# Pairing whole feature rows into one two-row VectorE multiply in the pairwise-interaction kernel

A Trainium2 kernel in raw Bass, reviewed for correctness before it was run.

## The reference

~~~python
import numpy as np
import jax
import jax.numpy as jnp
def _softmax(x, axis=-1):
    return jax.nn.softmax(x, axis=axis)
def _gelu(x):
    return jax.nn.gelu(x, approximate=True)
def _silu(x):
    return jax.nn.silu(x)
def _sigmoid(x):
    return jax.nn.sigmoid(x)
def _layernorm(x, axis=-1, eps=1e-05):
    m = jnp.mean(x, axis=axis, keepdims=True)
    v = jnp.var(x, axis=axis, keepdims=True)
    return (x - m) / jnp.sqrt(v + eps)
def _scatter_add(tgt, idx, src, axis=0):
    return tgt.at[idx].add(src)
def _segment_sum(src, seg, n):
    return jax.ops.segment_sum(src, seg, n)
kernel_name = 'mk_rec_standalone_d1_rec_r8_e301df'
def setup_inputs(seed: int=0):
    np.random.seed(seed)
    _w = jnp.asarray
    def _rec_inputs():
        import jax
        import jax.numpy as jnp
        _rk = jax.random.key(seed)
        r_x = -0.000392918 + 0.999932 * jax.random.normal(jax.random.fold_in(_rk, 1), (2048, 32, 64), jnp.float32)
        return r_x
    r_x = _rec_inputs()
    def _L0_rec_setup():
        import jax, jax.numpy as jnp
        import numpy as np
        B, F, E = (1024, 32, 64)
        key = jax.random.key(seed)
        k1, k2 = jax.random.split(key)
        x = jax.random.normal(k1, (B, F, E), dtype=jnp.float32)
        W = jax.random.normal(k2, (E, E), dtype=jnp.float32) * (1.0 / np.sqrt(E))
        return {'x': x, 'W': W}
    _L0_rec_all = _L0_rec_setup()
    _L0_rec_in = {k: v for k, v in _L0_rec_all.items() if k in ('W',)}
    del _L0_rec_all
    return {'r_x': r_x, 'L0_rec_W': _L0_rec_in['W']}
def reference(r_x, L0_rec_W):
    import jax
    import jax.numpy as jnp
    def _L0_rec_ref(x, W):
        import jax, jax.numpy as jnp
        import numpy as np
        B, F, E = (1024, 32, 64)
        f = x.shape[1]
        i_idx, j_idx = jnp.triu_indices(f, k=1)
        xw = jnp.einsum('bfe,ed->bfd', x, W)
        return xw[:, i_idx, :] * x[:, j_idx, :]
    y = _L0_rec_ref(r_x, L0_rec_W)
    return y
_drawn_inputs = setup_inputs
def setup_inputs(seed=0):
    import zlib
    import numpy as np
    out = dict(_drawn_inputs(seed))
    spreads = {}
    factors = {}
    for name, (base, spread) in spreads.items():
        noise = np.random.default_rng([zlib.crc32(name.encode()), seed]).standard_normal(out[name].shape)
        drawn = base * np.exp(spread * noise) if base else spread * noise
        out[name] = jnp.asarray(drawn.astype(out[name].dtype))
    for name, factor in factors.items():
        out[name] = (out[name] * factor).astype(out[name].dtype)
    return out
~~~

## The kernel before

This version passed the check below.

~~~python
from contextlib import ExitStack
import concourse.bass as bass
from concourse import mybir
ALU = mybir.AluOpType
F32 = mybir.dt.float32
LANES = 128
ROWS = 4
XBUFS = 2
GROUP = 8
FIRST = 4
CUTS = (0, 165, 330, 496)
CHUNKS = len(CUTS) - 1
ALIGN = 256
def pair_pieces(F):
    chunks = [[] for _ in range(CHUNKS)]
    at = 0
    for i in range(F - 1):
        j = i + 1
        while j < F:
            c = next(c for c in range(CHUNKS) if at < CUTS[c + 1])
            n = min(F - j, CUTS[c + 1] - at)
            chunks[c].append((i, j, n, at - CUTS[c]))
            at += n
            j += n
    return chunks
def pairwise_interaction_kernel(nc: bass.Bass, x: bass.AP, W: bass.AP, out: bass.AP):
    B, F, E = x.shape
    PAIRS = F * (F - 1) // 2
    TILES = B // LANES
    LOADS = TILES // ROWS
    GROUPS = F // GROUP
    PAIRED = GROUP // 2
    SLOT = max(CUTS[c + 1] - CUTS[c] for c in range(CHUNKS))
    chunks = pair_pieces(F)
    assert B % (LANES * ROWS) == 0 and CUTS[-1] == PAIRS
    assert 2 * E == LANES and F % GROUP == 0 and GROUP == 2 * FIRST and PAIRED * LANES == 512
    x_loads = x.rearrange("(g p r) f e -> g p r f e", p=LANES, r=ROWS)
    out_tiles = out.rearrange("(g p r) q e -> g r p (q e)", p=LANES, r=ROWS)
    with ExitStack() as ctx:
        def sb(name, shape):
            return ctx.enter_context(nc.sbuf_tensor(name, shape, F32))
        def psum(name, shape):
            return ctx.enter_context(nc.psum_tensor(name, shape, F32))
        def sem(name):
            return ctx.enter_context(nc.semaphore(name))
        skew = -(-nc.sbuf_base // 32) * 32 % ALIGN
        if skew:
            sb("skew", [LANES, (ALIGN - skew) // 4])
        x_sb = [sb(f"x_sb{n}", [LANES, ROWS, F, E]) for n in range(XBUFS)]
        xw_first = [sb(f"xw_first{n}", [LANES, GROUP, E]) for n in range(2)]
        xw_rest = sb("xw_rest", [LANES, F - GROUP, E])
        out_ring = [sb(f"out_ring{n}", [LANES, SLOT * E]) for n in range(CHUNKS)]
        W_sb = sb("W_sb", [LANES, E])
        identity = sb("identity", [LANES, LANES])
        xT_sb = [sb(f"xT_sb{n}", [LANES, PAIRED, LANES]) for n in range(2)]
        xwT_sb = [sb(f"xwT_sb{n}", [LANES, PAIRED, LANES]) for n in range(2)]
        xT_ps = [psum(f"xT_ps{n}", [LANES, PAIRED, LANES]) for n in range(2)]
        xwT_ps = [[psum(f"xwT_ps{n}_{odd}", [LANES, PAIRED, LANES]) for odd in range(2)] for n in range(2)]
        xw_ps = [psum(f"xw_ps{n}", [LANES, GROUP, E]) for n in range(2)]
        W_landed = sem("W_landed")
        identity_zeroed = sem("identity_zeroed")
        identity_ready = sem("identity_ready")
        x_landed = [[sem(f"x_landed{n}_{r}") for r in range(ROWS if n == 0 else 1)] for n in range(LOADS)]
        transposed = sem("transposed")
        xT_copied = sem("xT_copied")
        first_projected = sem("first_projected")
        projected = [sem(f"projected{odd}") for odd in range(2)]
        xwT_copied = sem("xwT_copied")
        turned_back = sem("turned_back")
        xw_copied = sem("xw_copied")
        chunk_ready = sem("chunk_ready")
        stored = [sem(f"stored{n}") for n in range(CHUNKS)]
        block = ctx.enter_context(nc.Block())
        @block.gpsimd
        def _(pool):
            nc.gpsimd.memset(identity[:], 0.0).then_inc(identity_zeroed, 1)
            pool.wait_ge(identity_zeroed, 1)
            nc.gpsimd.affine_select(out=identity[:], in_=identity[:], compare_op=ALU.not_equal, fill=1.0,
                                    base=0, pattern=[[-1, LANES]], channel_multiplier=1).then_inc(identity_ready, 1)
        @block.sync
        def _(sp):
            for r in range(ROWS):
                sp.dma_start(x_sb[0][:, r], x_loads[0, :, r]).then_inc(x_landed[0][r], 16)
            for g in range(1, XBUFS):
                sp.dma_start(x_sb[g][:], x_loads[g]).then_inc(x_landed[g][0], 16)
            for t in range(TILES):
                g, r = divmod(t, ROWS)
                for c in range(CHUNKS):
                    sp.wait_ge(chunk_ready, t * CHUNKS + c + 1)
                    q0, q1 = CUTS[c], CUTS[c + 1]
                    sp.dma_start(out_tiles[g, r, :, q0 * E:q1 * E],
                                 out_ring[c][:, 0:(q1 - q0) * E]).then_inc(stored[c], 16)
            for slot in range(CHUNKS):
                sp.wait_ge(stored[slot], 16 * TILES)
        groups = [(t, g) for t in range(TILES) for g in range(GROUPS)][1:]
        def xw_of(t, g):
            return xw_first[t % 2][:] if g == 0 else xw_rest[:, (g - 1) * GROUP:g * GROUP, :]
        @block.tensor
        def _(pe):
            def transpose_pairs(t, f, n, to):
                load, r = divmod(t, ROWS)
                buf = load % XBUFS
                if f == 0 and r < len(x_landed[load]):
                    pe.wait_ge(x_landed[load][r], 16)
                for m in range(n):
                    two = x_sb[buf][:, r, f + 2 * m:f + 2 * m + 2, :].rearrange("p f e -> p (f e)")
                    last = nc.tensor.transpose(to[:, m, :], two, identity[:])
                last.then_inc(transposed, 1)
            def project_first(half):
                pe.wait_ge(xT_copied, half + 1)
                for m in range(FIRST // 2):
                    for odd in range(2):
                        rows = slice(odd * E, (odd + 1) * E)
                        last = nc.tensor.matmul(xwT_ps[half][odd][:, m, 0:E], xT_sb[half][rows, m, :],
                                                W_sb[rows, :], start=True, stop=True)
                last.then_inc(first_projected, 1)
            def transpose_group(s):
                t, g = groups[s]
                pe.wait_ge(xT_copied, s + 1)
                transpose_pairs(t, g * GROUP, PAIRED, xT_ps[s % 2])
            def project_group(s):
                pe.wait_ge(xT_copied, s + 3)
                if s < 2:
                    pe.wait_ge(xw_copied, s + 1)
                else:
                    pe.wait_ge(xwT_copied, s - 1)
                for odd in range(2):
                    rows = slice(odd * E, (odd + 1) * E)
                    nc.tensor.matmul(xwT_ps[s % 2][odd][rows, :, :], W_sb[rows, :], xT_sb[s % 2][rows, :, :],
                                     start=True, stop=True).then_inc(projected[odd], 1)
            def turn_back_group(s):
                pe.wait_ge(xwT_copied, s + 1)
                if s >= 2:
                    pe.wait_ge(xw_copied, s + 1)
                for m in range(PAIRED):
                    two = xw_ps[s % 2][:, 2 * m:2 * m + 2, :].rearrange("p f e -> p (f e)")
                    last = nc.tensor.transpose(two, xwT_sb[s % 2][:, m, :], identity[:])
                last.then_inc(turned_back, 1)
            pe.wait_ge(identity_ready, 1)
            for half in range(2):
                transpose_pairs(0, half * FIRST, FIRST // 2, xT_ps[half])
            pe.wait_ge(W_landed, 32)
            for half in range(2):
                project_first(half)
            transpose_group(0)
            for s in range(len(groups)):
                if s + 1 < len(groups):
                    transpose_group(s + 1)
                project_group(s)
                if s > 0:
                    turn_back_group(s - 1)
            turn_back_group(len(groups) - 1)
        @block.scalar
        def _(act):
            def copy_first(half):
                act.wait_ge(first_projected, half + 1)
                for odd in range(2):
                    last = nc.scalar.copy(xw_first[0][:, half * FIRST + odd:(half + 1) * FIRST:2, :],
                                          xwT_ps[half][odd][:, 0:FIRST // 2, 0:E])
                last.then_inc(xw_copied, 1)
            def copy_xT(s):
                act.wait_ge(transposed, s + 3)
                nc.scalar.copy(xT_sb[s % 2][:], xT_ps[s % 2][:]).then_inc(xT_copied, 1)
            def copy_xwT(s):
                for odd in range(2):
                    rows = slice(odd * E, (odd + 1) * E)
                    act.wait_ge(projected[odd], s + 1)
                    last = nc.scalar.copy(xwT_sb[s % 2][rows, :, :], xwT_ps[s % 2][odd][rows, :, :])
                last.then_inc(xwT_copied, 1)
            def copy_xw(s):
                t, g = groups[s]
                if g == 1 and t > 0:
                    act.wait_ge(chunk_ready, t * CHUNKS)
                    done, r = divmod(t - 1, ROWS)
                    if r == ROWS - 1 and done + XBUFS < LOADS:
                        act.dma_start(x_sb[done % XBUFS][:], x_loads[done + XBUFS]).then_inc(
                            x_landed[done + XBUFS][0], 16)
                act.wait_ge(turned_back, s + 1)
                nc.scalar.copy(xw_of(t, g), xw_ps[s % 2][:]).then_inc(xw_copied, 1)
            for odd in range(2):
                act.dma_start(W_sb[odd * E:(odd + 1) * E, :], W).then_inc(W_landed, 16)
            for half in range(2):
                act.wait_ge(transposed, half + 1)
                nc.scalar.copy(xT_sb[half][:, 0:FIRST // 2, :], xT_ps[half][:, 0:FIRST // 2, :]).then_inc(xT_copied, 1)
            for half in range(2):
                copy_first(half)
            copy_xT(0)
            for s in range(len(groups)):
                if s + 1 < len(groups):
                    copy_xT(s + 1)
                copy_xwT(s)
                if s > 0:
                    copy_xw(s - 1)
            copy_xw(len(groups) - 1)
        @block.vector
        def _(dve):
            for t in range(TILES):
                load, r = divmod(t, ROWS)
                buf = load % XBUFS
                for c in range(CHUNKS):
                    if t > 0:
                        dve.wait_ge(stored[c], 16 * t)
                    slot = out_ring[c][:].rearrange("p (q e) -> p q e", e=E)
                    for i, j, n, place in chunks[c]:
                        if i == 0 and r < len(x_landed[load]):
                            dve.wait_ge(x_landed[load][r], 16)
                        if j == i + 1 and t == 0 and i in (0, FIRST):
                            dve.wait_ge(xw_copied, i // FIRST + 1)
                        elif j == i + 1 and i % GROUP == 0:
                            dve.wait_ge(xw_copied, t * GROUPS + i // GROUP + 2)
                        one = xw_of(t, i // GROUP)[:, i % GROUP:i % GROUP + 1, :]
                        last = nc.vector.tensor_tensor(
                            slot[:, place:place + n, :], one.to_broadcast([LANES, n, E]),
                            x_sb[buf][:, r, j:j + n, :], ALU.mult)
                    last.then_inc(chunk_ready, 1)
def kernel(r_x, L0_rec_W):
    import numpy as _np
    import concourse.bacc as _bacc
    from concourse import mybir as _mybir
    from concourse.bass_utils import run_bass_kernel_spmd as _run
    nc = _bacc.Bacc("TRN2", target_bir_lowering=False, num_devices=1)
    arrays, args = {}, []
    for name, a in (("x", r_x), ("W", L0_rec_W)):
        a = _np.ascontiguousarray(a)
        arrays[f"in_{name}_dram"] = a
        args.append(nc.dram_tensor(f"in_{name}_dram", a.shape, _mybir.dt.from_np(a.dtype), kind="ExternalInput").ap())
    batch, features, width = arrays["in_x_dram"].shape
    out = nc.dram_tensor("out_dram", (batch, features * (features - 1) // 2, width), _mybir.dt.float32,
                         kind="ExternalOutput").ap()
    pairwise_interaction_kernel(nc, *args, out)
    r = _run(nc, [arrays], core_ids=[0])
    return r.results[0]["out_dram"]
~~~

## The change

The vector engine issues one multiply per row of the pair triangle, and each short instruction pays a fixed cost. The change joins an even row `i` with row `i + 1` into one `tensor_tensor` whose access patterns carry an extra dimension of two. Row `i + 1` is one pair shorter, so the joined instruction produces one surplus pair. The following piece overwrites that pair, and its operand comes from the next batch row, which the code now waits for.

~~~diff
--- before.py
+++ after.py
@@ -22,8 +22,22 @@
             chunks[c].append((i, j, n, at - CUTS[c]))
             at += n
             j += n
     return chunks
+def join_rows(pieces, F):
+    joined, at = [], 0
+    while at < len(pieces):
+        i, j, n, place = pieces[at]
+        both = i % 2 == 0 and j == i + 1 and at + 2 < len(pieces)
+        if both and j + n == F and pieces[at + 1][2] == n - 1:
+            joined.append((i, j, n, place, 2))
+            at += 2
+        else:
+            joined.append((i, j, n, place, 1))
+            at += 1
+    return joined
+def twice(ap, step):
+    return bass.AP(ap.tensor, ap.offset, [ap.ap[0], [step, 2], *ap.ap[1:]])
 def pairwise_interaction_kernel(nc: bass.Bass, x: bass.AP, W: bass.AP, out: bass.AP):
     B, F, E = x.shape
     PAIRS = F * (F - 1) // 2
     TILES = B // LANES
@@ -31,8 +45,9 @@
     GROUPS = F // GROUP
     PAIRED = GROUP // 2
     SLOT = max(CUTS[c + 1] - CUTS[c] for c in range(CHUNKS))
     chunks = pair_pieces(F)
+    joined_chunks = [join_rows(pieces, F) for pieces in chunks]
     assert B % (LANES * ROWS) == 0 and CUTS[-1] == PAIRS
     assert 2 * E == LANES and F % GROUP == 0 and GROUP == 2 * FIRST and PAIRED * LANES == 512
     x_loads = x.rearrange("(g p r) f e -> g p r f e", p=LANES, r=ROWS)
     out_tiles = out.rearrange("(g p r) q e -> g r p (q e)", p=LANES, r=ROWS)
@@ -200,19 +215,26 @@
                 for c in range(CHUNKS):
                     if t > 0:
                         dve.wait_ge(stored[c], 16 * t)
                     slot = out_ring[c][:].rearrange("p (q e) -> p q e", e=E)
-                    for i, j, n, place in chunks[c]:
+                    whole = r + 1 < ROWS
+                    pieces = joined_chunks[c] if whole else [(*piece, 1) for piece in chunks[c]]
+                    for i, j, n, place, rows in pieces:
                         if i == 0 and r < len(x_landed[load]):
                             dve.wait_ge(x_landed[load][r], 16)
+                            if whole and r + 1 < len(x_landed[load]):
+                                dve.wait_ge(x_landed[load][r + 1], 16)
                         if j == i + 1 and t == 0 and i in (0, FIRST):
                             dve.wait_ge(xw_copied, i // FIRST + 1)
                         elif j == i + 1 and i % GROUP == 0:
                             dve.wait_ge(xw_copied, t * GROUPS + i // GROUP + 2)
-                        one = xw_of(t, i // GROUP)[:, i % GROUP:i % GROUP + 1, :]
-                        last = nc.vector.tensor_tensor(
-                            slot[:, place:place + n, :], one.to_broadcast([LANES, n, E]),
-                            x_sb[buf][:, r, j:j + n, :], ALU.mult)
+                        one = xw_of(t, i // GROUP)[:, i % GROUP:i % GROUP + 1, :].to_broadcast([LANES, n, E])
+                        to = slot[:, place:place + n, :]
+                        xj = x_sb[buf][:, r, j:j + n, :]
+                        if rows == 1:
+                            last = nc.vector.tensor_tensor(to, one, xj, ALU.mult)
+                        else:
+                            last = nc.vector.tensor_tensor(twice(to, n * E), twice(one, E), twice(xj, E), ALU.mult)
                     last.then_inc(chunk_ready, 1)
 def kernel(r_x, L0_rec_W):
     import numpy as _np
     import concourse.bacc as _bacc
~~~

## The check

The check is the build for the chip, then a run in the instruction-level simulator with its race detector on. The run must end, and the outputs must be finite and agree with the reference within bounds. The ways it can end:

A. it passes
B. a data race: two accesses to the same memory (SBUF, PSUM or DRAM) that nothing orders, a PSUM bank conflict among them
C. a semaphore race: a wait that different increments can meet, or an increment or clear that is not ordered with a wait and can change what the wait sees
D. deadlock or hang: instructions wait on each other for ever, whether the build finds the cycle, the simulator stops, or the run times out
E. NaN or inf turns up in an output or on the way
F. wrong values: finite, but they differ from the reference by more than the check allows
G. a read of memory that was never written or still holds another tile's data, or an access out of bounds
H. the build refuses the kernel: no space, an operand or instruction that the hardware rules do not allow, or a check of the builder such as low-precision accumulation
I. the chip stops the program with an error

## The review, before the run

**Which rows are joined.** `pair_pieces` with cuts 0, 165, 330, 496 gives these chunks:
- Chunk 0 holds rows 0–4 whole and 20 pairs of row 5. Joins are 0/1 and 2/3. Row 4 stays single because `at + 2 < len(pieces)` reads 6 < 6.
- Chunk 1 starts with 6 pairs of row 5, then rows 6–12, then 5 pairs of row 13. Joins are 6/7, 8/9 and 10/11. Row 12 stays single (9 < 9).
- Chunk 2 starts with 13 pairs of row 13, then rows 14–30. Joins run from 14/15 to 28/29, and row 30 is single.

**Surplus pair.** A join at `place` writes `place` to `place + 2n - 1`, where the two rows own only `2n - 1` pairs.
- For 0/1 the surplus lands at 61, where row 2 begins.
- For 2/3 (61, n = 29) it lands at 118, where row 4 begins.
- For 28/29 (160, n = 3) it lands at 165, row 30's only place, inside the 166-pair slot.
- A join is never the last piece, so the same chunk always overwrites the surplus before `last.then_inc(chunk_ready, 1)`.

**Surplus read.** `twice(xj, E)` ends at feature F, which is `x_sb[buf][:, r + 1, 0, :]`.
- `whole = r + 1 < ROWS` keeps it inside the buffer.
- Load 0 has one semaphore per row, and the new `dve.wait_ge(x_landed[load][r + 1], 16)` covers the read.
- Later loads land whole under `x_landed[load][0]`.
- SP issues all four row loads before any wait, so no cycle arises.

**Projected rows.** `i` is even, and GROUP = 8 and FIRST = 4 are even, so rows `i` and `i + 1` share a buffer and a copied half. The waits at i = 0, 4, 8, 16 and 24 all sit on surviving first members or singles. `twice(one, E)` steps one feature row and stays within `xw_first` or `xw_rest`.

**Access patterns.** Output is [n·E, 2], [E, n], [1, E]. The broadcast operand is [E, 2], [0, n], [1, E], and x is [E, 2], [E, n], [1, E]. That is three free dimensions each, matching the three 3-D patterns the Trainium skill gives for this instruction ("DVE: scalar operands, raw-bit mode, write accounting and state across instructions"). Dim 0 stays the partition step. The largest step is 31·64 = 1984 elements. No output element is named twice by one instruction.

**Reuse in flight.**
- `out_ring[c]` is rewritten only after `dve.wait_ge(stored[c], 16 * t)`.
- `x_sb` is reloaded after `act.wait_ge(chunk_ready, t * CHUNKS)`. The surplus read stays in the same load, so it is covered.
- `xw_first` and `xw_rest` reuse is guarded by the same wait.
- `chunk_ready` still rises once per chunk, so SP's and ACT's counts hold.

**PSUM, semaphores and numerics.** The TensorE and ScalarE programs are untouched. Kept products use the same fp32 operands as before.

**Least trusted place.** The surplus write and the next piece's write hit the same 64 elements of `out_ring[c]` with no semaphore between them. The overlap occurs 13 times per tile wherever r < 3. Correct values need the later VectorE write to land last.

The Trainium skill ("VectorE: DVE Perf Modes") says the next operation normally starts after the pipe empties. It warns only of stale same-engine read-after-write. Here nothing is read back by VectorE, and the only reader is the store behind `chunk_ready`.

The old kernel already relies on in-order completion, since one increment covers a whole chunk. However, it contains no overlapping same-engine writes without a wait, so it does not show how the race detector treats such a pair. A detector that demands a semaphore for every same-engine overlap would report this one at t = 0, chunk 0, place 61. In-order write-after-write on one engine is more likely accepted, but no line of code settles it.

Chances: A 0.53, B 0.37, C 0.01, D 0.01, E 0.01, F 0.02, G 0.01, H 0.03, I 0.01.

Forecast: A.

## The result

The version failed with a data race.

~~~text
RaceCondition: Single-core race (core 0)
WRITE(out_ring0) without proper synchronization with prior op WRITE(out_ring0) which is DVE instruction #1, but this WRITE is only synchronized with DVE instructions through #0.
Prior Instruction I-1671 : DVE TensorTensor wait:S[xw_copied]>=1 out=[dt.float32@out_ring0_set:[[10624, 128], [1, 3968]]] in=[dt.float32@xw_first0_set:[[512, 128], [64, 2], [0, 31], [1, 64]], dt.float32@x_sb0_set+64:[[8192, 128], [64, 2], [1, 1984]]] op=AluOpType.mult 
Current Instruction I-1672 : DVE TensorTensor out=[dt.float32@out_ring0_set+3904:[[10624, 128], [1, 3712]]] in=[dt.float32@xw_first0_set+128:[[512, 128], [64, 2], [0, 29], [1, 64]], dt.float32@x_sb0_set+192:[[8192, 128], [64, 2], [1, 1856]]] op=AluOpType.mult 
~~~

## The repair

A later version passed the same check. Against the failing version:

~~~diff
--- before.py
+++ after.py
@@ -23,20 +23,6 @@
             at += n
             j += n
     return chunks
-def join_rows(pieces, F):
-    joined, at = [], 0
-    while at < len(pieces):
-        i, j, n, place = pieces[at]
-        both = i % 2 == 0 and j == i + 1 and at + 2 < len(pieces)
-        if both and j + n == F and pieces[at + 1][2] == n - 1:
-            joined.append((i, j, n, place, 2))
-            at += 2
-        else:
-            joined.append((i, j, n, place, 1))
-            at += 1
-    return joined
-def twice(ap, step):
-    return bass.AP(ap.tensor, ap.offset, [ap.ap[0], [step, 2], *ap.ap[1:]])
 def pairwise_interaction_kernel(nc: bass.Bass, x: bass.AP, W: bass.AP, out: bass.AP):
     B, F, E = x.shape
     PAIRS = F * (F - 1) // 2
@@ -46,7 +32,6 @@
     PAIRED = GROUP // 2
     SLOT = max(CUTS[c + 1] - CUTS[c] for c in range(CHUNKS))
     chunks = pair_pieces(F)
-    joined_chunks = [join_rows(pieces, F) for pieces in chunks]
     assert B % (LANES * ROWS) == 0 and CUTS[-1] == PAIRS
     assert 2 * E == LANES and F % GROUP == 0 and GROUP == 2 * FIRST and PAIRED * LANES == 512
     x_loads = x.rearrange("(g p r) f e -> g p r f e", p=LANES, r=ROWS)
@@ -72,7 +57,7 @@
         xT_ps = [psum(f"xT_ps{n}", [LANES, PAIRED, LANES]) for n in range(2)]
         xwT_ps = [[psum(f"xwT_ps{n}_{odd}", [LANES, PAIRED, LANES]) for odd in range(2)] for n in range(2)]
         xw_ps = [psum(f"xw_ps{n}", [LANES, GROUP, E]) for n in range(2)]
-        W_landed = sem("W_landed")
+        W_landed = [sem(f"W_landed{odd}") for odd in range(2)]
         identity_zeroed = sem("identity_zeroed")
         identity_ready = sem("identity_ready")
         x_landed = [[sem(f"x_landed{n}_{r}") for r in range(ROWS if n == 0 else 1)] for n in range(LOADS)]
@@ -96,6 +81,8 @@
         def _(sp):
             for r in range(ROWS):
                 sp.dma_start(x_sb[0][:, r], x_loads[0, :, r]).then_inc(x_landed[0][r], 16)
+                if r == 0:
+                    sp.dma_start(W_sb[E:, :], W).then_inc(W_landed[1], 16)
             for g in range(1, XBUFS):
                 sp.dma_start(x_sb[g][:], x_loads[g]).then_inc(x_landed[g][0], 16)
             for t in range(TILES):
@@ -154,7 +141,8 @@
             pe.wait_ge(identity_ready, 1)
             for half in range(2):
                 transpose_pairs(0, half * FIRST, FIRST // 2, xT_ps[half])
-            pe.wait_ge(W_landed, 32)
+            for odd in range(2):
+                pe.wait_ge(W_landed[odd], 16)
             for half in range(2):
                 project_first(half)
             transpose_group(0)
@@ -192,8 +180,7 @@
                             x_landed[done + XBUFS][0], 16)
                 act.wait_ge(turned_back, s + 1)
                 nc.scalar.copy(xw_of(t, g), xw_ps[s % 2][:]).then_inc(xw_copied, 1)
-            for odd in range(2):
-                act.dma_start(W_sb[odd * E:(odd + 1) * E, :], W).then_inc(W_landed, 16)
+            act.dma_start(W_sb[0:E, :], W).then_inc(W_landed[0], 16)
             for half in range(2):
                 act.wait_ge(transposed, half + 1)
                 nc.scalar.copy(xT_sb[half][:, 0:FIRST // 2, :], xT_ps[half][:, 0:FIRST // 2, :]).then_inc(xT_copied, 1)
@@ -216,24 +203,17 @@
                     if t > 0:
                         dve.wait_ge(stored[c], 16 * t)
                     slot = out_ring[c][:].rearrange("p (q e) -> p q e", e=E)
-                    whole = r + 1 < ROWS
-                    pieces = joined_chunks[c] if whole else [(*piece, 1) for piece in chunks[c]]
-                    for i, j, n, place, rows in pieces:
+                    for i, j, n, place in chunks[c]:
                         if i == 0 and r < len(x_landed[load]):
                             dve.wait_ge(x_landed[load][r], 16)
-                            if whole and r + 1 < len(x_landed[load]):
-                                dve.wait_ge(x_landed[load][r + 1], 16)
                         if j == i + 1 and t == 0 and i in (0, FIRST):
                             dve.wait_ge(xw_copied, i // FIRST + 1)
                         elif j == i + 1 and i % GROUP == 0:
                             dve.wait_ge(xw_copied, t * GROUPS + i // GROUP + 2)
-                        one = xw_of(t, i // GROUP)[:, i % GROUP:i % GROUP + 1, :].to_broadcast([LANES, n, E])
-                        to = slot[:, place:place + n, :]
-                        xj = x_sb[buf][:, r, j:j + n, :]
-                        if rows == 1:
-                            last = nc.vector.tensor_tensor(to, one, xj, ALU.mult)
-                        else:
-                            last = nc.vector.tensor_tensor(twice(to, n * E), twice(one, E), twice(xj, E), ALU.mult)
+                        one = xw_of(t, i // GROUP)[:, i % GROUP:i % GROUP + 1, :]
+                        last = nc.vector.tensor_tensor(
+                            slot[:, place:place + n, :], one.to_broadcast([LANES, n, E]),
+                            x_sb[buf][:, r, j:j + n, :], ALU.mult)
                     last.then_inc(chunk_ready, 1)
 def kernel(r_x, L0_rec_W):
     import numpy as _np
~~~

## Which parts matter

Each of these was run through the same check:

- only the part of the repair at lines 219 to 236 (from `whole = r + 1 < ROWS`) of the failing version: passed the check

## Why

The fault is the joined write in `nc.vector.tensor_tensor(twice(to, n * E), twice(one, E), twice(xj, E), ALU.mult)`. Nothing waits for its completion before the next piece, which writes some of the same bytes.

A join writes 2n pairs, while rows `i` and `i + 1` own only 2n − 1. `join_rows` keeps each piece's original `place`, so the next piece begins on the surplus pair. In chunk 0 the first join has place 0 and n = 31. It covers 62 × 64 = 3968 elements, the `[1, 3968]` of the prior instruction. Rows 0 and 1 own 31 + 30 = 61 pairs, so the next join starts at place 61. That is element 61 × 64 = 3904, the `out_ring0_set+3904` of the current instruction. Elements 3904 to 3967 of each partition are therefore written twice.

The trip can be counted from the message. The prior instruction waits for `S[xw_copied]>=1`, which the code gives only for `t == 0` and i = 0. The current instruction reads `xw_first0_set+128`, which is row 2. So this is t = 0, chunk 0, the first two DVE multiplies.

Between them the vector program has no wait. For i = 2 neither `i in (0, FIRST)` nor `i % GROUP == 0` holds, and `last.then_inc(chunk_ready, 1)` comes only after the chunk's last piece. Hence "only synchronized with DVE instructions through #0" although the prior write is #1. Sharing the engine's queue did not count as order for two overlapping writes.

The design intends program order to decide which write remains. The same overlap occurs 13 times in every tile with r < 3: two joins in chunk 0, three in chunk 1 and eight in chunk 2. The tool stopped at the first.

The repair at lines 219 to 236 goes back to one instruction per piece of `chunks[c]`. Within a chunk each piece then ends at `place + n`, exactly where the next begins, so no two instructions of one chunk write the same bytes. Reuse in a later tile is still ordered by `dve.wait_ge(stored[c], 16 * t)`. That part alone passed the check, so it decides the matter. It is a cure, since the double write is gone, at the price of the saved instructions. It also drops the extra `x_landed[load][r + 1]` wait, which only the surplus read needed.

Deleting `join_rows`, `twice` and `joined_chunks` is cleaning up: those definitions write nothing by themselves. The split of `W_landed` into two semaphores and the move of one W load to the sync queue have nothing to do with this fault, since the part passed without them.

A semaphore on each join, awaited before the following piece, would order the two writes and keep the joining; not run. Its cost might cancel the gain. The evidence does not settle whether the values would have been right, because the run stopped at the race.

## On a chip

Nothing shown settles whether the chip would go wrong: the Trainium skill's VectorE page says the drain between operations is not a data-visibility fence and reports stale same-engine read-after-write, but no measurement of two overlapping writes. All these operands start at partition 0, so by that page's model the later instruction is not held until the earlier one finishes. If the surplus write landed last, by the code pair (2, 3) would hold projected row 1 times feature 0 of the next batch row.

## The review in hindsight

The review found the cause, naming the overlap at "t = 0, chunk 0, place 61" and the missing semaphore, yet chose A and left B at 0.37. The step that went wrong is "In-order write-after-write on one engine is more likely accepted, but no line of code settles it." It judged queue order more likely than not to satisfy the detector.

The code held a hint the review passed over. The GpSimd program puts `pool.wait_ge(identity_zeroed, 1)` between `memset` and `affine_select`, two instructions of one engine on the same tensor. That pair also has a read-after-write, so it is a hint and not proof. It does show the passing kernel spending a semaphore on a same-engine dependency.

The review also leaned on the next operation normally starting after the pipe empties. The same page adds that this gap is no visibility fence and that an operation which is not held starts earlier. One `chunk_ready` increment per chunk rests on completion order over disjoint writes, and the review rightly noted that it does not show how an overlapping pair is treated.

## What to carry to other kernels

When instructions are merged by letting one write past its own range and the next overwrite the excess, compare each output range with its successor's. In hand-synchronised code an overlap of two VectorE writes is a write-after-write that the race detector wants ordered by a wait or an explicit drain, even when the instructions are adjacent in the queue. One increment at the end of a batch was accepted for disjoint writes, but it did not order writes inside the batch against one another.
